# A change to a kernel

A Trainium2 kernel in raw Bass. Each change is traced through the code before it is run; then its result is given, and at the end why.

## The inputs

From the reference program:

~~~python
kernel_name = 'mk_xattn_ffn_d1_seqx_r2_7ed6f2'
~~~

The reference program's inputs, by name, type and shape:

~~~text
x: float32 [16, 224, 512]
ctx_1024: float32 [16, 750, 512]
L0_xattn_Wq: float32 [512, 512]
L0_xattn_Wk: float32 [512, 512]
L0_xattn_Wv: float32 [512, 512]
L0_xattn_Wo: float32 [512, 512]
L0_ffn_W_sw: float32 [512, 8]
L0_ffn_b_sw: float32 [8]
L0_ffn_W1: float32 [8, 512, 2048]
L0_ffn_b1: float32 [8, 2048]
L0_ffn_W2: float32 [8, 2048, 512]
L0_ffn_b2: float32 [8, 512]
~~~

## The kernel

This version passes the check below. Parts that the changes do not touch are left out, as marked.

~~~python
from contextlib import ExitStack
import concourse.bass as bass
from concourse import mybir
ALU = mybir.AluOpType
ACT = mybir.ActivationFunctionType
AX_X = mybir.AxisListType.X
F32 = mybir.dt.float32
F32R = mybir.dt.float32r
BF16 = mybir.dt.bfloat16
I32 = mybir.dt.int32
U32 = mybir.dt.uint32
P = 128
EPS = 1e-5
STRETCH = 2.0 ** 0.5 / 1.41421
NOWHERE = 65536.0
C_ID, C_LOW, C_ONE, C_BASE, C_RANK, C_TOK, C_END = 0, 128, 240, 352, 368, 384, 386
def wait_alone(eng, sem, count, settled):
    if not isinstance(count, int):
        count = eng.compute_val(count)
        eng.wait_ge(settled, 1)
    eng.wait_ge(sem, count)
def later(eng, sem, count):
    if not (isinstance(count, int) and count <= 0):
        eng.wait_ge(sem, count)
MID_LINKS = 37
class Links:
    def __init__(self, eng, sem):
        self.eng, self.sem, self.base, self.n = eng, sem, 0, 0
# ... lines 29 to 31 left out
    def count(self):
        return self.base + self.n
    def done(self):
        self.eng.wait_ge(self.sem, self.count())
class Shapes:
    def __init__(self, x, ctx_t, w1, w2):
        self.B, self.L, self.D = x.shape
        self.S = ctx_t.shape[3]
# ... lines 40 to 45 left out
        self.TP = 112
        self.NT = self.L // self.TP
        self.KC = self.D // P
        self.SP = 125
        self.NS = self.S // self.SP
        self.G = self.H // 4
        self.HALF = self.S // 2
        self.ROW = 2 * self.D + 4
def attention_phase(nc, sh, x, ctx_t, wk_t, wv_t, wq_t, wo_t, w_sw, b_sw, consts, slots, out):
    B, L, D, S, KC, G, NS, TP, NT = sh.B, sh.L, sh.D, sh.S, sh.KC, sh.G, sh.NS, sh.TP, sh.NT
    SP, HALF, HD, ROW, E, CAP, T = sh.SP, sh.HALF, sh.HD, sh.ROW, sh.E, sh.CAP, sh.T
    NI = G * NS
    SCALE = float(HD) ** -0.5
    KQ = 12 * 16
    with ExitStack() as ctx:
        def sb(name, shape, dt=F32):
            return ctx.enter_context(nc.sbuf_tensor(name, shape, dt))
        def sem(name):
            return ctx.enter_context(nc.semaphore(name))
        ps_s = ctx.enter_context(nc.psum_tensor("ps_scores", [P, 2, 2, 512], F32))
        ps_o = ctx.enter_context(nc.psum_tensor("ps_o", [P, 512], F32))
        ps_a = ctx.enter_context(nc.psum_tensor("ps_a", [P, 512], F32))
        ps_b = ctx.enter_context(nc.psum_tensor("ps_b", [P, 512], F32))
        ps_c = ctx.enter_context(nc.psum_tensor("ps_c", [P, 512], F32))
        w_hl = {n: sb(f"w{n}_hl", [P, 2, KC, D], F32R) for n in "kvqo"}
# ... lines 71 to 77 left out
        raw = sb("ctx_raw", [P, 2, S])
        ctx_hl = sb("ctx_hl", [P, 2, KC, S], F32R)
        v_sb = sb("v_sb", [P, NS, D])
        kq_hl = sb("kq_hl", [P, 2, 2, 4 * L], F32R)
        k_st = sb("k_st", [P, 2, 4, S], F32R)
        q_st = sb("q_st", [P, 4, G, L], F32R)
# ... lines 84 to 92 stand in the diff
        mv1 = sb("mv1", [TP, NT, 2])
        mv2 = sb("mv2", [TP, NT, 2])
        var1 = sb("var1", [TP, NT])
        var2 = sb("var2", [TP, NT])
        rstd1 = sb("rstd1", [TP, NT])
# ... lines 98 to 107 left out
        posb = sb("posb", [TP, NT, E])
        eoff = sb("eoff", [TP, NT, E])
        cum = sb("cum", [TP, E])
        red = sb("red", [TP, 12, NT])
        slot_i = sb("slot_i", [TP, NT], I32)
# ... lines 113 to 119 stand in the diff
        qst_in = sem("qst_in")
        sent = sem("sent")
        k_proj, v_proj, q_proj = sem("k_proj"), sem("v_proj"), sem("q_proj")
        xn_turned, wo_out, x2_turned = sem("xn_turned"), sem("wo_out"), sem("x2_turned")
        logits_out, pos_out = sem("logits_out"), sem("pos_out")
        scores_out, pv_out = sem("scores_out"), sem("pv_out")
        w_hi, w_lo = sem("w_hi"), sem("w_lo")
        ctx_hi, ctx_lo = sem("ctx_hi"), sem("ctx_lo")
        k_hi, k_lo, q_hi, q_lo = sem("k_hi"), sem("k_lo"), sem("q_hi"), sem("q_lo")
        xnt_hi, xnt_lo, o_hi, o_lo = sem("xnt_hi"), sem("xnt_lo"), sem("o_hi"), sem("o_lo")
        x2t_hi, x2t_lo = sem("x2t_hi"), sem("x2t_lo")
        v_ready, probs_ready = sem("v_ready"), sem("probs_ready")
        router_sig = sem("router_sig")
        prep, mhalf_set = sem("prep"), sem("mhalf_set")
        cleared = sem("cleared")
        var1_ready, var2_ready = sem("var1_ready"), sem("var2_ready")
        rstd1_ready, rstd2_ready = sem("rstd1_ready"), sem("rstd2_ready")
        xn_ready, x2_ready, xn2_ready = sem("xn_ready"), sem("x2_ready"), sem("xn2_ready")
        z_ready, hot_ready, rows_ready = sem("z_ready"), sem("hot_ready"), sem("rows_ready")
        dve_link, pool_link = sem("dve_link"), sem("pool_link")
# ... lines 140 to 152 stand in the diff
            if not (isinstance(count, int) and count <= 0):
                hold(eng, s, count)
        def x_rows(b):
            return x[b].rearrange("(i p) d -> p i d", p=TP)
        block = ctx.enter_context(nc.Block())
# ... lines 158 to 210 stand in the diff
            body(B - 1, last=True)
        @block.gpsimd
        def _(pool):
            link = Links(pool, pool_link)
# ... lines 215 to 224 stand in the diff
                hold(pool, pool_link, link.count())
                nc.gpsimd.tensor_tensor(rstd[:], var[:], mhalf[:], ALU.pow).then_inc(done, 1)
            def scatter(r):
                hold(pool, rows_ready, r + 1)
                for i in range(NT):
                    nc.gpsimd.indirect_dma_start(
                        out=slots, out_offset=bass.IndirectOffsetOnAxis(ap=slot_i[:, i:i + 1].bitcast(U32), axis=0),
                        in_=rows[:, i, :], in_offset=None, bounds_check=T - 1, oob_is_err=False).then_inc(sent, 16)
                for i in range(NT):
                    nc.gpsimd.indirect_dma_start(
                        out=out, out_offset=bass.IndirectOffsetOnAxis(ap=drop_i[:, i:i + 1].bitcast(U32), axis=0),
                        in_=xn2[:, i, :], in_offset=None, bounds_check=T - 1, oob_is_err=False).then_inc(sent, 16)
# ... lines 237 to 239 left out
            hold(pool, cleared, 2)
            n = T // TP // 4
            for q in range(4):
                dst = slots[q * n * TP:(q + 1) * n * TP, :].rearrange("(i p) c -> p i c", p=TP)
                pool.dma_start(dst, rows[:, 0:1, :].broadcast_to([TP, n, ROW])).then_inc(sent, 16)
            def body(b, first=False, last=False):
# ... lines 246 to 253 stand in the diff
            assert link.n == 2
            with pool.Fori(1, B - 1) as b:
                link.base, link.n = 2 * b, 0
                body(b)
            link.base, link.n = 2 * (B - 1), 0
            body(B - 1, last=True)
            inverse_std(var2_ready, rstd2_ready, mv2, var2, rstd2, B - 1)
            scatter(B - 1)
            hold(pool, sent, 64 * (B + 1))
        @block.scalar
# ... lines 264 to 292 stand in the diff
                nc.scalar.activation(probs[0:SP, i % 3].rearrange("p (a h) l -> p a (h l)", a=2),
                                     ps_s[0:SP, i % 2, :, 0:2 * L], ACT.Sigmoid).then_inc(probs_ready, 1)
            def attended(b, g):
                act.wait_ge(pv_out, NI * b + NS * (g + 1))
                nc.scalar.copy(o_hl[:, 0, g, :], ps_o[:, 0:L]).then_inc(o_hi, 1)
            def router(r):
# ... lines 299 to 317 stand in the diff
                    if i in (2, 5, 8, 11):
# ... lines 319 to 334 stand in the diff
            v = nc.vector
            link = Links(dve, dve_link)
            def less(dst, whole, hi, scale=None):
                if scale is None:
# ... lines 339 to 352 stand in the diff
                for i in range(NT):
                    link(v.bn_stats(st[:, i, :], src(i)))
                hold(dve, dve_link, link.count())
                for i in range(NT):
                    ins = v.bn_aggr(mv[:, i, :], st[:, i, :])
                    if i < NT - 1:
# ... lines 359 to 366 stand in the diff
                                    ALU.subtract, ALU.mult).then_inc(xn_ready, 1)
# ... lines 368 to 375 stand in the diff
                less(tok_hl[:, 1, :, cols], source[:, 0:KC * TP].rearrange("p (c t) -> p c t", t=TP),
                     tok_hl[:, 0, :, cols]).then_inc(done, 1)
# ... lines 378 to 393 stand in the diff
            def norm2(r):
                dve.wait_ge(rstd2_ready, r + 1)
                for i in range(NT):
                    v.tensor_scalar(xn2[:, i, :], rows[:, i, D:2 * D], mv2[:, i, 0:1], rstd2[:, i:i + 1],
                                    ALU.subtract, ALU.mult).then_inc(xn2_ready, 1)
# ... lines 399 to 404 left out
            def choose(r, bank):
# ... lines 406 to 420 left out
                v.tensor_tensor(hot16[:], cand[:], wide(best), ALU.is_equal).then_inc(hot_ready, 1)
                link(v.tensor_tensor(hot[:], cand[:], wide(best), ALU.is_equal))
            def scale_tokens(r):
# ... lines 424 to 442 left out
            def place_tokens(r, bank):
# ... lines 444 to 461 left out
                link(v.tensor_copy(rows[:, :, 2 * D].bitcast(I32), token))
                link(v.tensor_scalar(token, token, float(L), None, ALU.add))
                link(v.tensor_tensor(xn2[:, 0, :], rows[:, 0, 0:D], rows[:, 0, D:2 * D], ALU.add))
                link.done()
                v.tensor_tensor(xn2[:, 1, :], rows[:, 1, 0:D], rows[:, 1, D:2 * D], ALU.add).then_inc(rows_ready, 1)
# ... lines 467 to 477 stand in the diff
            v.tensor_copy(sw_hl[:, :, 0:E], sw_raw[:]).then_inc(prep, 1)
            dve.wait_ge(prep, 4)
            less(sw_hl[:, :, E:2 * E], sw_raw[:], sw_hl[:, :, 0:E]).then_inc(prep, 1)
            v.tensor_copy(low16[:], cst[0:TP, C_LOW:C_LOW + TP]).then_inc(prep, 1)
            v.tensor_copy(one16[:], cst[0:TP, C_ONE:C_ONE + TP]).then_inc(prep, 1)
            def body(b, first=False, last=False):
                k_split(b, 0, 0)
                k_split(b, 0, 1)
# ... lines 486 to 524 stand in the diff
                link.base, link.n = start + MID_LINKS * (b - 1), 0
                body(b)
# ... lines 527 to 541 stand in the diff
            def project_k(b, g, h, part=None):
                bank = k_bank(g, h)
                chunks = range(KC) if part is None else ((0,), (1, 2), (3,))[part]
                for k in chunks:
                    if g == 0 and h == 0:
                        pe.wait_ge(ctx_lo, 4 * b + k + 1)
                    for n, (a, c) in enumerate(three):
                        last = mm(bank[:, 0:HALF + 1], w_hl["k"][:, a, k, g * P:(g + 1) * P],
                                  ctx_hl[:, c, k, h * (HALF - 1):h * (HALF - 1) + HALF + 1],
                                  start=(k == 0 and n == 0), stop=(k == KC - 1 and n == 2))
                if part in (None, 2):
                    last.then_inc(k_proj, 1)
            def project_v(b, t):
                for k in range(KC):
                    for n, (a, c) in enumerate(three):
# ... lines 557 to 569 stand in the diff
                        last = mm(bank[0:TP, :], o_hl[:, a, g, i * TP:(i + 1) * TP], w_hl["o"][:, c, g, :],
                                  start=(g == 0 and n == 0), stop=(g == G - 1 and n == 2))
                last.then_inc(wo_out, 1)
            def turn(src, i, bank, done):
                for k in range(KC):
                    last = nc.tensor.transpose(bank[:, k * TP:(k + 1) * TP], src[:, i, k * P:(k + 1) * P], ident)
                last.then_inc(done, 1)
            def scores(b, i):
                g, t = divmod(i, NS)
                if t == 0:
                    pe.wait_ge(kst_in[g % 2], KQ * (2 * b + g // 2 + 1))
                if i == 0:
                    pe.wait_ge(qst_in, KQ * (b + 1))
# ... lines 583 to 588 left out
            def attend(b, i):
                g, t = divmod(i, NS)
                if i == 0:
                    pe.wait_ge(v_ready, NS * (b + 1))
# ... lines 593 to 600 left out
            def route(r, bank):
                pe.wait_ge(x2t_lo, 2 * r + 2)
                for i in range(NT):
                    for k in range(KC):
                        for a in (0, 1):
                            last = mm(bank[0:TP, i * P:(i + 1) * P], tok_hl[:, a, k, i * TP:(i + 1) * TP],
                                      sw_hl[:, k, :], start=(k == 0 and a == 0), stop=(k == KC - 1 and a == 1))
                last.then_inc(logits_out, 1)
            def count(r, bank):
                pe.wait_ge(hot_ready, r + 1)
                mm(bank[0:TP, 0:E], low16[:], hot16[:, 0, :], start=True, stop=True)
                mm(bank[0:TP, E:2 * E], low16[:], hot16[:, 1, :], start=True, stop=False)
# ... lines 613 to 689 stand in the diff
                attend(b, NI - 1)
# ... lines 691 to 708 stand in the diff
    NF = FC // P
    FT = CH * NF
    with ExitStack() as ctx:
        def sb(name, shape, dt=F32):
            return ctx.enter_context(nc.sbuf_tensor(name, shape, dt))
        def sem(name):
            return ctx.enter_context(nc.semaphore(name))
# ... lines 716 to 733 left out
        cst_in = sem("cst_in2")
# ... lines 735 to 745 left out
        def hold(eng, s, count):
            wait_alone(eng, s, count, b1_scaled)
# ... lines 748 to 754 left out
        def _(sp):
# ... lines 756 to 761 left out
            def load_slots(e):
                after(sp, xs_turned, KC * e)
                sp.dma_start(xs_in[:], slot_rows(e)[:, :, 0:D]).then_inc(xs_in_s, 16)
            def load_residual(e):
                after(sp, res_ready, 2 * e)
                sp.dma_start(res[:], slot_rows(e)[:, :, D:ROW]).then_inc(res_in, 16)
                sp.dma_start(b2_sb[:, 0, :], b2[e].partition_broadcast(TP)).then_inc(b2_in, 16)
            load_slots(0)
            sp.dma_start(idt[:], consts[0:TP, C_ID:C_ID + TP]).then_inc(cst_in, 16)
            sp.dma_start(b1_sb[:], b1).then_inc(cst_in, 16)
# ... lines 772 to 774 left out
            def body(e, last=False):
                for c in range(4, CH):
                    load_chunk(e, c)
                    if c == 5 and not last:
                        load_slots(e + 1)
                if not last:
                    for c in range(4):
                        load_chunk(e + 1, c)
                    load_residual(e + 1)
# ... lines 784 to 787 left out
        def _(pool):
# ... lines 789 to 799 left out
            def body(e, first=False):
                split_w2(e, 0)
                split_w2(e, 1)
                if not first:
                    store(e - 1)
                hold(pool, res_in, 16 * (e + 1))
                hold(pool, b2_in, 16 * (e + 1))
                if not first:
                    hold(pool, stored, 16 * NST * e)
                nc.gpsimd.tensor_copy(tok[:], res[:, :, D].bitcast(I32)).then_inc(res_ready, 1)
                nc.gpsimd.tensor_tensor(res_b[:], res[:, :, 0:D], b2_sb[:, 0:1, :].broadcast_to([TP, NST, D]),
                                        ALU.add).then_inc(res_ready, 1)
                for c in range(2, CH):
                    split_w2(e, c)
# ... lines 814 to 819 left out
        def _(act):
            act.wait_ge(cst_in, 32)
            nc.scalar.activation(b1s[:], b1_sb[:], ACT.Copy, scale=STRETCH).then_inc(b1_scaled, 1)
            act.wait_ge(b1_scaled, 1)
            def split_w1(e, c):
# ... lines 825 to 827 left out
                nc.scalar.copy(w1_hl[:, c % 2, 0], w1_raw[:, c % 4]).then_inc(w1_hi, 1)
            def split_slots(e):
                for k in range(KC):
                    act.wait_ge(xs_turned, KC * e + k + 1)
                    nc.scalar.copy(xs_hl[:, 0, k, :], ps_h[:, k, 0:CAP]).then_inc(xs_hi, 1)
# ... lines 833 to 839 left out
            def body(e, last=False):
                for c in range(CH):
                    if not (last and c == CH - 1):
                        split_w1(e + (c + 1) // CH, (c + 1) % CH)
                    for f in (NF * c, NF * c + 1):
                        gelu(e, f)
                    if c == CH - 1 and not last:
                        split_slots(e + 1)
# ... lines 848 to 854 left out
        def _(dve):
            v = nc.vector
            def less(dst, whole, hi):
                return v.tensor_tensor(dst, whole, hi.bitcast(F32), ALU.subtract)
            def split_w1(e, c):
                dve.wait_ge(w1_hi, CH * e + c + 1)
                less(w1_hl[:, c % 2, 1], w1_raw[:, c % 4], w1_hl[:, c % 2, 0]).then_inc(w1_lo, 1)
            def split_w2(e, c):
                dve.wait_ge(w2_hi, CH * e + c + 1)
                less(w2_hl[:, c % 2, 1], w2_raw[:, c % 4], w2_hl[:, c % 2, 0]).then_inc(w2_lo, 1)
            def split_slots(e):
                for k in range(KC):
                    dve.wait_ge(xs_hi, KC * e + k + 1)
                    less(xs_hl[:, 1, k, :], ps_h[:, k, 0:CAP], xs_hl[:, 0, k, :]).then_inc(xs_lo, 1)
# ... lines 869 to 881 left out
            def body(e, first=False, last=False):
                for c in range(CH):
                    if not (last and c == CH - 1):
                        split_w1(e + (c + 1) // CH, (c + 1) % CH)
                    split_w2(e, c)
                    for f in (NF * c, NF * c + 1):
                        split_hidden(e, f)
                    if c == 0 and not first:
                        results(e - 1)
                    if c == CH - 1 and not last:
                        split_slots(e + 1)
# ... lines 893 to 900 left out
        def _(pe):
            mm = nc.tensor.matmul
# ... lines 903 to 937 left out
            def body(e, last=False):
                for c in range(CH - 2):
                    hidden(e, c + 1)
                    outputs(e, c)
                hidden(e, CH - 1)
                outputs(e, CH - 2, (0,))
                if not last:
                    turn_slots(e + 1)
                outputs(e, CH - 2, (1,))
                if not last:
                    hidden(e + 1, 0)
                outputs(e, CH - 1)
# ... lines 950 to 974 left out
def kernel(x, ctx_1024, L0_xattn_Wq, L0_xattn_Wk, L0_xattn_Wv, L0_xattn_Wo, L0_ffn_W_sw, L0_ffn_b_sw,
# ... lines 976 to 979 left out
    B, L, D = x.shape
    S = ctx_1024.shape[1]
    E, _, F = L0_ffn_W1.shape
    KC, CH = D // P, F // 256
# ... lines 984 to 1005 left out
~~~

## The check

Each version is built for the chip and then run in the instruction-level simulator with its race detector on. The run must end, and the outputs must be finite and agree with the reference within bounds. A version can fail by a data race, a semaphore race, a deadlock, NaN or inf, wrong values, a read of memory that it has not written, or a refusal by the build. The simulator fills memory that was never written with NaN and refuses most reads of bytes that still belong to an earlier tile. The race detector takes semaphore waits and drains, with what follows from them, as order. Queue order serves between TensorE's matmuls and transposes, except in the row-tile case below; on another engine it does not order a compute instruction's write after an earlier compute instruction's read, whatever the distance. It also counts as data races, when nothing orders them, two engines on one PSUM bank and 32-partition quadrant, reads included; two matmuls from different row tiles of one tiling mode into one bank and quadrant; and two Pool instructions in which different Q7 cores both read or both write the same 16 partitions, the cores being counted from each operand's start partition. A wait on an engine's compute instruction covers its earlier compute instructions. Most reads of SBUF or PSUM bytes last written under another tensor's name are refused, padding included.

## Change 1, to the kernel above

~~~diff
--- before.py
+++ after.py
@@ -84,9 +84,12 @@
         probs = sb("probs", [P, 3, 4, L])
         tok_hl = sb("tok_hl", [P, 2, KC, L], F32R)
         o_hl = sb("o_hl", [P, 2, G, L], F32R)
-        x_in = sb("x_in", [TP, NT, D])
-        x_res = sb("x_res", [TP, NT, D])
-        rows = sb("rows", [TP, NT, ROW])
+        x_in_all = sb("x_in", [P, NT, D])
+        x_in = x_in_all[0:TP]
+        x_res_all = sb("x_res", [P, NT, D])
+        x_res = x_res_all[0:TP]
+        rows_all = sb("rows", [P, NT, ROW])
+        rows = rows_all[0:TP]
         xn2 = sb("xn2", [TP, NT, D])
         st1 = sb("st1", [TP, NT, 6])
         st2 = sb("st2", [TP, NT, 6])
@@ -113,7 +116,7 @@
         drop_i = sb("drop_i", [TP, NT], I32)
         cst_in = sem("cst_in")
         w_in = [sem(f"w_in{i}") for i in range(4)]
-        raw_in = [sem("raw_in0"), sem("raw_in1")]
+        raw_in = [sem(f"raw_in{k}") for k in range(4)]
         x_in_s = sem("x_in_s")
         xres_in = sem("xres_in")
         kst_in = [sem("kst_in0"), sem("kst_in1")]
@@ -140,13 +143,23 @@
         ident = cst[0:TP, C_ID:C_ID + TP]
         three = ((0, 0), (0, 1), (1, 0))
         w_order = (("k", wk_t), ("v", wv_t), ("q", wq_t), ("o", wo_t))
-        w_tmp = (v_sb[:, 0:4, :], probs[:, :, :, :].rearrange("p a h l -> p (a h l)")[:, 0:KC * D].rearrange("p (c d) -> p c d", d=D))
+        def as_weights(t, dims):
+            return t.rearrange(f"p {dims} -> p ({dims})")[:, 0:KC * D].rearrange("p (c d) -> p c d", d=D)
+        w_tmp = (v_sb[:, 0:4, :], as_weights(probs[:], "a b c"), as_weights(rows_all[:], "a b"),
+                 as_weights(probs[:], "a b c"))
+        K_BUF, Q_BUF = (0, 0, 1, 0), 1
+        def ctx_raw(k):
+            return raw[:, k, :] if k < 2 else (x_in_all, x_res_all)[k - 2][:].rearrange("p i d -> p (i d)")[:, 0:S]
         def k_bank(g, h):
-            return ((ps_a, ps_b), (ps_b, ps_c), (ps_b, ps_c), (ps_a, ps_b))[g][h]
+            return ((ps_a, ps_b), (ps_b, ps_c), (ps_b, ps_a), (ps_c, ps_a))[g][h]
         def v_bank(t):
-            return (ps_c, ps_a, ps_b, ps_b, ps_c, ps_a)[t]
-        def q_bank(i):
-            return (ps_c, ps_a)[i]
+            return (ps_b, ps_c, ps_a, ps_a, ps_b, ps_c)[t]
+        def turn_bank(b, i):
+            return ((ps_a, ps_b) if isinstance(b, int) and b == 0 else (ps_b, ps_c))[i]
+        def q_bank(b, i):
+            return ((ps_c, ps_a) if isinstance(b, int) and b == 0 else (ps_a, ps_b))[i]
+        x2_bank = (ps_a, ps_c)
+        o_bank = (ps_c, ps_a)
         def hold(eng, s, count):
             wait_alone(eng, s, count, mhalf_set)
         def after(eng, s, count):
@@ -158,53 +171,58 @@
         @block.sync
         def _(sp):
             sp.dma_start(w_tmp[0], wk_t).then_inc(w_in[0], 16)
-            sp.dma_start(raw[:, 0, :], ctx_t[0, 0]).then_inc(raw_in[0], 16)
-            sp.dma_start(raw[:, 1, :], ctx_t[0, 1]).then_inc(raw_in[1], 16)
-            sp.dma_start(x_in[:], x_rows(0)).then_inc(x_in_s, 16)
+            for k in range(KC):
+                sp.dma_start(ctx_raw(k), ctx_t[0, k]).then_inc(raw_in[k], 16)
+            sp.dma_start(w_tmp[1], wv_t).then_inc(w_in[1], 16)
+            sp.dma_start(w_tmp[2], wq_t).then_inc(w_in[2], 16)
             sp.dma_start(cst[:], consts).then_inc(cst_in, 16)
-            sp.dma_start(w_tmp[1], wv_t).then_inc(w_in[1], 16)
             sp.dma_start(sw_raw[:], w_sw).then_inc(cst_in, 16)
             sp.dma_start(bsw[:], b_sw.partition_broadcast(TP)[:, None, :].broadcast_to([TP, NT, E])).then_inc(cst_in, 16)
-            for k in (2, 3):
-                hold(sp, ctx_lo, k - 1)
-                sp.dma_start(raw[:, k % 2, :], ctx_t[0, k]).then_inc(raw_in[k % 2], 16)
-            for n in (2, 3):
-                hold(sp, w_lo, n - 1)
-                sp.dma_start(w_tmp[n % 2], w_order[n][1]).then_inc(w_in[n], 16)
+            hold(sp, ctx_lo, 3)
+            sp.dma_start(x_in, x_rows(0)).then_inc(x_in_s, 16)
+            hold(sp, w_lo, 2)
+            sp.dma_start(w_tmp[3], wo_t).then_inc(w_in[3], 16)
             def stack_k(b, g):
                 hold(sp, k_lo, 8 * b + 2 * g + 2)
                 after(sp, scores_out, NI * b + NS * (g - 1))
                 for j in range(4):
                     for s, part in enumerate((0, 0, 1)):
                         sp.dma_start(k_st[32 * s:32 * s + 32, g % 2, j, :].bitcast(F32),
-                                     kq_hl[32 * j:32 * j + 32, g % 2, part, 0:S].bitcast(F32)).then_inc(kst_in[g % 2], 16)
+                                     kq_hl[32 * j:32 * j + 32, K_BUF[g], part, 0:S].bitcast(F32)).then_inc(kst_in[g % 2], 16)
             def stack_q(b):
                 hold(sp, q_lo, 2 * b + 2)
                 after(sp, scores_out, NI * b)
                 for j in range(4):
                     for s, part in enumerate((0, 1, 0)):
                         sp.dma_start(q_st[32 * s:32 * s + 32, j, :, :].rearrange("p g l -> p (g l)").bitcast(F32),
-                                     kq_hl[32 * j:32 * j + 32, 0, part, :].bitcast(F32)).then_inc(qst_in, 16)
+                                     kq_hl[32 * j:32 * j + 32, Q_BUF, part, :].bitcast(F32)).then_inc(qst_in, 16)
             def body(b, last=False, first=False):
+                if not first:
+                    stack_q(b)
+                stack_k(b, 0)
                 if not last:
                     for k in (0, 1):
-                        hold(sp, ctx_lo, 4 * b + k + 3)
-                        sp.dma_start(raw[:, k, :], ctx_t[b + 1, k]).then_inc(raw_in[k], 16)
-                stack_k(b, 0)
+                        hold(sp, ctx_lo, 4 * b + k + 1)
+                        sp.dma_start(ctx_raw(k), ctx_t[b + 1, k]).then_inc(raw_in[k], 16)
+                    hold(sp, ctx_lo, 4 * b + 3)
+                    hold(sp, xn_turned, 2 * b + 2)
+                    sp.dma_start(x_in, x_rows(b + 1)).then_inc(x_in_s, 16)
+                if first:
+                    stack_q(b)
+                else:
+                    hold(sp, x2_ready, 2 * b)
+                if not last:
+                    hold(sp, ctx_lo, 4 * b + 4)
+                    sp.dma_start(ctx_raw(3), ctx_t[b + 1, 3]).then_inc(raw_in[3], 16)
                 stack_k(b, 1)
+                stack_k(b, 2)
                 if not last:
-                    hold(sp, xn_turned, 2 * b + 2)
-                    sp.dma_start(x_in[:], x_rows(b + 1)).then_inc(x_in_s, 16)
-                stack_q(b)
-                stack_k(b, 2)
+                    hold(sp, xn_turned, 2 * b + 4)
+                    sp.dma_start(ctx_raw(2), ctx_t[b + 1, 2]).then_inc(raw_in[2], 16)
                 stack_k(b, 3)
                 if not last:
-                    for k in (2, 3):
-                        hold(sp, ctx_lo, 4 * b + k + 3)
-                        sp.dma_start(raw[:, k - 2, :], ctx_t[b + 1, k]).then_inc(raw_in[k - 2], 16)
-                if not first:
-                    hold(sp, x2_ready, 2 * b)
-                sp.dma_start(x_res[:], x_rows(b)).then_inc(xres_in, 16)
+                    hold(sp, ctx_lo, 4 * b + 8)
+                sp.dma_start(x_res, x_rows(b)).then_inc(xres_in, 16)
             body(0, first=True)
             with sp.Fori(1, B - 1) as b:
                 body(b)
@@ -215,10 +233,10 @@
             nc.gpsimd.memset(mhalf[:], -0.5).then_inc(mhalf_set, 1)
             def split_hi(b):
                 for k in range(KC):
-                    hold(pool, raw_in[k % 2], 16 * (2 * b + k // 2 + 1))
+                    hold(pool, raw_in[k], 16 * (b + 1))
                     if k == 0:
                         after(pool, k_proj, 8 * b)
-                    nc.gpsimd.tensor_copy(ctx_hl[:, 0, k, :], raw[:, k % 2, :]).then_inc(ctx_hi, 1)
+                    nc.gpsimd.tensor_copy(ctx_hl[:, 0, k, :], ctx_raw(k)).then_inc(ctx_hi, 1)
             def inverse_std(ready, done, mv, var, rstd, n):
                 hold(pool, ready, n + 1)
                 link(nc.gpsimd.tensor_scalar(var[:], mv[:, :, 1], EPS, None, ALU.add))
@@ -246,8 +264,8 @@
                 if not first:
                     inverse_std(var2_ready, rstd2_ready, mv2, var2, rstd2, b - 1)
                 if not last:
+                    inverse_std(var1_ready, rstd1_ready, mv1, var1, rstd1, b + 1)
                     split_hi(b + 1)
-                    inverse_std(var1_ready, rstd1_ready, mv1, var1, rstd1, b + 1)
                 if not first:
                     scatter(b - 1)
             body(0, first=True)
@@ -264,29 +282,32 @@
         def _(act):
             for n, (name, _) in enumerate(w_order):
                 act.wait_ge(w_in[n], 16)
-                nc.scalar.copy(w_hl[name][:, 0], w_tmp[n % 2]).then_inc(w_hi, 1)
+                nc.scalar.copy(w_hl[name][:, 0], w_tmp[n]).then_inc(w_hi, 1)
             def k_split(b, g, h):
                 if h == 0:
-                    later(act, kst_in[g % 2], KQ * (2 * b + g // 2))
-                    if g == 2:
+                    if g == 0:
+                        later(act, kst_in[1], KQ * 2 * b)
+                    elif g == 1:
+                        act.wait_ge(kst_in[0], KQ * (2 * b + 1))
+                    elif g == 2:
                         act.wait_ge(qst_in, KQ * (b + 1))
+                    else:
+                        act.wait_ge(kst_in[1], KQ * (2 * b + 1))
                 act.wait_ge(k_proj, 8 * b + 2 * g + h + 1)
                 bank = k_bank(g, h)
-                nc.scalar.copy(kq_hl[:, g % 2, 0, h * HALF:(h + 1) * HALF], bank[:, h:h + HALF]).then_inc(k_hi, 1)
+                nc.scalar.copy(kq_hl[:, K_BUF[g], 0, h * HALF:(h + 1) * HALF], bank[:, h:h + HALF]).then_inc(k_hi, 1)
             def turned(b, i, source, done, sem_in):
                 act.wait_ge(sem_in, 2 * b + i + 1)
                 dst = tok_hl[:, 0, :, i * TP:(i + 1) * TP]
                 nc.scalar.copy(dst, source[:, 0:KC * TP].rearrange("p (c t) -> p c t", t=TP)).then_inc(done, 1)
             def values(b, t):
                 act.wait_ge(v_proj, NS * b + t + 1)
-                if isinstance(b, int) and b == 0 and t < 4:
-                    act.wait_ge(w_lo, 3)
                 nc.scalar.copy(v_sb[0:SP, t, :], v_bank(t)[0:SP, :]).then_inc(v_ready, 1)
             def queries(b, i):
                 act.wait_ge(q_proj, 2 * b + i + 1)
-                if i == 0:
-                    act.wait_ge(kst_in[0], KQ * (2 * b + 1))
-                nc.scalar.activation(kq_hl[:, 0, 0, 2 * L * i:2 * L * (i + 1)], q_bank(i)[:, 0:2 * L],
+                if i == 0 and not (isinstance(b, int) and b == 0):
+                    act.wait_ge(kst_in[0], KQ * 2 * b)
+                nc.scalar.activation(kq_hl[:, Q_BUF, 0, 2 * L * i:2 * L * (i + 1)], q_bank(b, i)[:, 0:2 * L],
                                      ACT.Copy, scale=SCALE).then_inc(q_hi, 1)
             def sigmoid(b, i):
                 act.wait_ge(scores_out, NI * b + i + 1)
@@ -299,19 +320,20 @@
                 act.wait_ge(z_ready, r + 1)
                 nc.scalar.activation(sgp[:], zed[:], ACT.Sigmoid).then_inc(router_sig, 1)
                 nc.scalar.activation(sgn[:], zed[:], ACT.Sigmoid, scale=-1.0).then_inc(router_sig, 1)
-            def body(b, first=False):
-                for g in (0, 1):
-                    k_split(b, g, 0)
-                    k_split(b, g, 1)
-                turned(b, 0, ps_a, xnt_hi, xn_turned)
-                turned(b, 1, ps_b, xnt_hi, xn_turned)
+            def body(b, first=False, last=False):
+                k_split(b, 0, 0)
+                k_split(b, 0, 1)
                 for t in (0, 1, 2):
                     values(b, t)
-                queries(b, 0)
-                queries(b, 1)
+                k_split(b, 1, 0)
+                k_split(b, 1, 1)
                 for t in (3, 4, 5):
                     values(b, t)
                 if first:
+                    for i in range(NT):
+                        turned(0, i, turn_bank(0, i), xnt_hi, xn_turned)
+                    for i in range(2):
+                        queries(0, i)
                     act.wait_ge(w_lo, 4)
                 for i in range(NI):
                     sigmoid(b, i)
@@ -319,16 +341,21 @@
                         k_split(b, 2 + i // 6, (i // 3) % 2)
                     if i in (7, 13, 19):
                         attended(b, i // 6 - 1)
-                    if not first and i in (14, 16):
-                        turned(b - 1, i // 16, (ps_c, ps_a)[i // 16], x2t_hi, x2_turned)
-                    if not first and i == 20:
+                    if not first and i in (0, 1):
+                        turned(b - 1, i, x2_bank[i], x2t_hi, x2_turned)
+                    if not first and i == 9:
                         router(b - 1)
+                    if not last and i in (12, 13):
+                        turned(b + 1, i - 12, turn_bank(b + 1, i - 12), xnt_hi, xn_turned)
+                    if not last and i in (15, 17):
+                        queries(b + 1, i // 17)
                 attended(b, G - 1)
             body(0, first=True)
-            with act.Fori(1, B) as b:
+            with act.Fori(1, B - 1) as b:
                 body(b)
-            turned(B - 1, 0, ps_b, x2t_hi, x2_turned)
-            turned(B - 1, 1, ps_c, x2t_hi, x2_turned)
+            body(B - 1, last=True)
+            turned(B - 1, 0, ps_c, x2t_hi, x2_turned)
+            turned(B - 1, 1, ps_b, x2t_hi, x2_turned)
             router(B - 1)
         @block.vector
         def _(dve):
@@ -339,14 +366,11 @@
                     return v.tensor_tensor(dst, whole, hi.bitcast(F32), ALU.subtract)
                 return v.scalar_tensor_tensor(out=dst, in0=whole, scalar=scale, in1=hi.bitcast(F32),
                                               op0=ALU.mult, op1=ALU.subtract)
-            v.memset(rows[:, 0, 0:2 * D], 0.0).then_inc(cleared, 1)
-            v.memset(rows[:, 0, 2 * D:ROW].bitcast(I32), int(NOWHERE)).then_inc(cleared, 1)
             v.memset(cum[:], 0.0).then_inc(prep, 1)
-            v.memset(rows[:, 1, 2 * D:ROW].bitcast(I32), 0).then_inc(prep, 1)
-            def split_lo(b):
-                for k in range(KC):
+            def split_lo(b, chunks=range(KC)):
+                for k in chunks:
                     dve.wait_ge(ctx_hi, 4 * b + k + 1)
-                    less(ctx_hl[:, 1, k, :], raw[:, k % 2, :], ctx_hl[:, 0, k, :]).then_inc(ctx_lo, 1)
+                    less(ctx_hl[:, 1, k, :], ctx_raw(k), ctx_hl[:, 0, k, :]).then_inc(ctx_lo, 1)
             def norm_stats(src, st, mv, ready, waits=()):
                 for s, c in waits:
                     later(dve, s, c)
@@ -359,8 +383,9 @@
                         link(ins)
                     else:
                         ins.then_inc(ready, 1)
+            def norm1_stats(b):
+                norm_stats(lambda i: x_in[:, i, :], st1, mv1, var1_ready, ((x_in_s, 16 * (b + 1)),))
             def norm1(b):
-                norm_stats(lambda i: x_in[:, i, :], st1, mv1, var1_ready, ((x_in_s, 16 * (b + 1)),))
                 dve.wait_ge(rstd1_ready, b + 1)
                 for i in range(NT):
                     v.tensor_scalar(x_in[:, i, :], x_in[:, i, :], mv1[:, i, 0:1], rstd1[:, i:i + 1],
@@ -368,8 +393,8 @@
             def k_split(b, g, h):
                 dve.wait_ge(k_hi, 8 * b + 2 * g + h + 1)
                 cols = slice(h * HALF, (h + 1) * HALF)
-                less(kq_hl[:, g % 2, 1, cols], k_bank(g, h)[:, h:h + HALF],
-                     kq_hl[:, g % 2, 0, cols]).then_inc(k_lo, 1)
+                less(kq_hl[:, K_BUF[g], 1, cols], k_bank(g, h)[:, h:h + HALF],
+                     kq_hl[:, K_BUF[g], 0, cols]).then_inc(k_lo, 1)
             def turned(b, i, source, ready, done):
                 dve.wait_ge(ready, 2 * b + i + 1)
                 cols = slice(i * TP, (i + 1) * TP)
@@ -378,16 +403,16 @@
             def queries(b, i):
                 dve.wait_ge(q_hi, 2 * b + i + 1)
                 cols = slice(2 * L * i, 2 * L * (i + 1))
-                less(kq_hl[:, 0, 1, cols], q_bank(i)[:, 0:2 * L], kq_hl[:, 0, 0, cols], SCALE).then_inc(q_lo, 1)
+                less(kq_hl[:, Q_BUF, 1, cols], q_bank(b, i)[:, 0:2 * L], kq_hl[:, Q_BUF, 0, cols], SCALE).then_inc(q_lo, 1)
             def attended(b, g):
                 dve.wait_ge(o_hi, G * b + g + 1)
                 less(o_hl[:, 1, g, :], ps_o[:, 0:L], o_hl[:, 0, g, :]).then_inc(o_lo, 1)
-            def residual(r, i):
+            def residual(r, i, banks=o_bank):
                 if i == 0:
                     dve.wait_ge(sent, 64 * (r + 1))
                     dve.wait_ge(xres_in, 16 * (r + 1))
                 dve.wait_ge(wo_out, 2 * r + i + 1)
-                v.tensor_tensor(rows[:, i, D:2 * D], (ps_c, ps_a)[i][0:TP, 0:D], x_res[:, i, :],
+                v.tensor_tensor(rows[:, i, D:2 * D], banks[i][0:TP, 0:D], x_res[:, i, :],
                                 ALU.add).then_inc(x2_ready, 1)
             def norm2_stats(r):
                 norm_stats(lambda i: rows[:, i, D:2 * D], st2, mv2, var2_ready, ((x2_ready, 2 * r + 2),))
@@ -467,11 +492,17 @@
             split_lo(0)
             dve.wait_ge(w_hi, 1)
             less(w_hl["k"][:, 1], w_tmp[0], w_hl["k"][:, 0]).then_inc(w_lo, 1)
+            norm1_stats(0)
             norm1(0)
             for n in (1, 2, 3):
                 name = w_order[n][0]
                 dve.wait_ge(w_hi, n + 1)
-                less(w_hl[name][:, 1], w_tmp[n % 2], w_hl[name][:, 0]).then_inc(w_lo, 1)
+                less(w_hl[name][:, 1], w_tmp[n], w_hl[name][:, 0]).then_inc(w_lo, 1)
+                if name == "q":
+                    dve.wait_ge(w_lo, 3)
+                    v.memset(rows[:, 0, 0:2 * D], 0.0).then_inc(cleared, 1)
+                    v.memset(rows[:, 0, 2 * D:ROW].bitcast(I32), int(NOWHERE)).then_inc(cleared, 1)
+                    v.memset(rows[:, 1, 2 * D:ROW].bitcast(I32), 0).then_inc(prep, 1)
             dve.wait_ge(cst_in, 48)
             v.memset(sw_hl[:].bitcast(I32), 0).then_inc(prep, 1)
             dve.wait_ge(prep, 3)
@@ -486,39 +517,47 @@
                 if not first:
                     residual(b - 1, 0)
                     residual(b - 1, 1)
+                    norm2_stats(b - 1)
+                    if not last:
+                        norm1_stats(b + 1)
+                    norm2(b - 1)
+                    if not last:
+                        norm1(b + 1)
                 k_split(b, 1, 0)
                 k_split(b, 1, 1)
-                turned(b, 0, ps_a, xnt_hi, xnt_lo)
-                turned(b, 1, ps_b, xnt_hi, xnt_lo)
-                if not first:
-                    norm2_stats(b - 1)
-                queries(b, 0)
-                queries(b, 1)
-                if not first:
-                    norm2(b - 1)
+                if first:
+                    for i in range(NT):
+                        turned(0, i, turn_bank(0, i), xnt_hi, xnt_lo)
+                    for i in range(2):
+                        queries(0, i)
+                    norm1_stats(1)
+                    norm1(1)
+                else:
+                    turned(b - 1, 0, x2_bank[0], x2t_hi, x2t_lo)
                 k_split(b, 2, 0)
+                if not first:
+                    turned(b - 1, 1, x2_bank[1], x2t_hi, x2t_lo)
                 k_split(b, 2, 1)
                 attended(b, 0)
+                if not first:
+                    choose(b - 1, ps_b)
                 k_split(b, 3, 0)
+                if not first:
+                    scale_tokens(b - 1)
                 k_split(b, 3, 1)
+                if not last:
+                    turned(b + 1, 0, turn_bank(b + 1, 0), xnt_hi, xnt_lo)
                 attended(b, 1)
-                if not first:
-                    turned(b - 1, 0, ps_c, x2t_hi, x2t_lo)
-                    turned(b - 1, 1, ps_a, x2t_hi, x2t_lo)
                 if not last:
-                    split_lo(b + 1)
-                if not first:
-                    choose(b - 1, ps_b)
+                    turned(b + 1, 1, turn_bank(b + 1, 1), xnt_hi, xnt_lo)
+                    split_lo(b + 1, (0, 1))
+                    queries(b + 1, 0)
+                    split_lo(b + 1, (2, 3))
+                    queries(b + 1, 1)
                 attended(b, 2)
-                if not first:
-                    scale_tokens(b - 1)
-                if not last:
-                    norm1(b + 1)
                 if not first:
                     place_tokens(b - 1, ps_c)
                 attended(b, 3)
-            links = []
-            links.append(link.n)
             body(0, first=True)
             start = link.n
             with dve.Fori(1, B - 1) as b:
@@ -527,15 +566,15 @@
                 assert link.n == MID_LINKS, link.n
             link.base, link.n = start + MID_LINKS * (B - 2), 0
             body(B - 1, last=True)
-            residual(B - 1, 0)
-            residual(B - 1, 1)
+            residual(B - 1, 0, (ps_b, ps_a))
+            residual(B - 1, 1, (ps_b, ps_a))
             norm2_stats(B - 1)
             norm2(B - 1)
-            turned(B - 1, 0, ps_b, x2t_hi, x2t_lo)
-            turned(B - 1, 1, ps_c, x2t_hi, x2t_lo)
+            turned(B - 1, 0, ps_c, x2t_hi, x2t_lo)
+            turned(B - 1, 1, ps_b, x2t_hi, x2t_lo)
             choose(B - 1, ps_a)
             scale_tokens(B - 1)
-            place_tokens(B - 1, ps_b)
+            place_tokens(B - 1, ps_c)
         @block.tensor
         def _(pe):
             mm = nc.tensor.matmul
@@ -557,13 +596,15 @@
                         last = mm(v_bank(t)[0:SP, :], ctx_hl[:, a, k, t * SP:(t + 1) * SP], w_hl["v"][:, c, k, :],
                                   start=(k == 0 and n == 0), stop=(k == KC - 1 and n == 2))
                 last.then_inc(v_proj, 1)
-            def project_q(b, i):
-                for g in (2 * i, 2 * i + 1):
+            def project_q(b, i, parts=(0, 1)):
+                for part in parts:
+                    g = 2 * i + part
                     for k in range(KC):
                         for n, (a, c) in enumerate(three):
-                            last = mm(q_bank(i)[:, (g % 2) * L:(g % 2 + 1) * L], w_hl["q"][:, a, k, g * P:(g + 1) * P],
+                            last = mm(q_bank(b, i)[:, part * L:(part + 1) * L], w_hl["q"][:, a, k, g * P:(g + 1) * P],
                                       tok_hl[:, c, k, :], start=(k == 0 and n == 0), stop=(k == KC - 1 and n == 2))
-                last.then_inc(q_proj, 1)
+                if 1 in parts:
+                    last.then_inc(q_proj, 1)
             def project_o(r, i, bank):
                 for g in range(G):
                     for n, (a, c) in enumerate(three):
@@ -613,77 +654,95 @@
                 mm(bank[0:TP, E:2 * E], one16[:], hot16[:, 0, :], start=False, stop=True)
                 mm(bank[0:TP, 2 * E:3 * E], one16[:], hot16[:, 0, :], start=True, stop=False)
                 mm(bank[0:TP, 2 * E:3 * E], one16[:], hot16[:, 1, :], start=False, stop=True).then_inc(pos_out, 1)
-            def body(b, first=False):
+            def body(b, first=False, last=False):
                 if first:
                     pe.wait_ge(w_lo, 1)
+                else:
+                    pe.wait_ge(q_lo, 2 * b + 1)
                 project_k(b, 0, 0)
+                if not first:
+                    pe.wait_ge(q_lo, 2 * b + 2)
                 project_k(b, 0, 1)
                 if not first:
                     pe.wait_ge(o_lo, G * b)
-                    project_o(b - 1, 0, ps_c)
+                    project_o(b - 1, 0, o_bank[0])
                     pe.wait_ge(k_lo, 8 * b + 1)
-                    project_o(b - 1, 1, ps_a)
+                    project_o(b - 1, 1, o_bank[1])
+                else:
+                    pe.wait_ge(w_lo, 2)
                 pe.wait_ge(k_lo, 8 * b + 2)
+                project_v(b, 0)
+                if not first:
+                    pe.wait_ge(x2_ready, 2 * b - 1)
+                project_v(b, 1)
+                if not first:
+                    pe.wait_ge(x2_ready, 2 * b)
+                project_v(b, 2)
+                pe.wait_ge(v_ready, NS * b + 1)
                 project_k(b, 1, 0)
-                if not first:
-                    pe.wait_ge(x2_ready, 2 * b - 1)
+                pe.wait_ge(v_ready, NS * b + 2)
                 project_k(b, 1, 1)
-                if first:
-                    pe.wait_ge(k_lo, 1)
-                    pe.wait_ge(cst_in, 48)
-                else:
-                    pe.wait_ge(x2_ready, 2 * b)
-                pe.wait_ge(xn_ready, 2 * b + 1)
-                turn(x_in, 0, ps_a, xn_turned)
-                pe.wait_ge(k_lo, 8 * b + 3)
-                pe.wait_ge(xn_ready, 2 * b + 2)
-                turn(x_in, 1, ps_b, xn_turned)
-                if first:
-                    pe.wait_ge(w_lo, 2)
-                pe.wait_ge(k_lo, 8 * b + 4)
-                project_v(b, 0)
-                pe.wait_ge(xnt_lo, 2 * b + 1)
-                project_v(b, 1)
-                pe.wait_ge(xnt_lo, 2 * b + 2)
-                project_v(b, 2)
-                if first:
-                    pe.wait_ge(w_lo, 3)
-                pe.wait_ge(v_ready, NS * b + 1)
-                project_q(b, 0)
-                pe.wait_ge(v_ready, NS * b + 2)
-                project_q(b, 1)
                 pe.wait_ge(v_ready, NS * b + 3)
                 project_v(b, 3)
-                pe.wait_ge(q_lo, 2 * b + 1)
+                pe.wait_ge(k_lo, 8 * b + 3)
                 project_v(b, 4)
-                pe.wait_ge(q_lo, 2 * b + 2)
+                pe.wait_ge(k_lo, 8 * b + 4)
                 project_v(b, 5)
+                if first:
+                    pe.wait_ge(cst_in, 48)
+                    for i in range(NT):
+                        pe.wait_ge(xn_ready, i + 1)
+                        pe.wait_ge(v_ready, 4 + i)
+                        turn(x_in, i, turn_bank(0, i), xn_turned)
+                    pe.wait_ge(w_lo, 3)
+                    pe.wait_ge(v_ready, 6)
+                    pe.wait_ge(xnt_lo, 2)
+                    project_q(0, 0)
+                    project_q(0, 1)
                 for i in range(NI):
                     scores(b, i)
-                    if i < 12:
+                    if not first:
                         if i == 0:
                             pe.wait_ge(v_ready, NS * b + 4)
+                            pe.wait_ge(xn2_ready, 2 * b - 1)
+                            turn(xn2, 0, x2_bank[0], x2_turned)
+                            pe.wait_ge(v_ready, NS * b + 5)
+                        if i == 1:
+                            pe.wait_ge(v_ready, NS * b + 6)
+                            pe.wait_ge(xn2_ready, 2 * b)
+                            turn(xn2, 1, x2_bank[1], x2_turned)
                         if i == 3:
-                            pe.wait_ge(v_ready, NS * b + 5)
+                            pe.wait_ge(x2t_lo, 2 * b - 1)
                         if i == 6:
-                            pe.wait_ge(v_ready, NS * b + 6)
-                        if i == 9:
                             pe.wait_ge(k_lo, 8 * b + 5)
+                            route(b - 1, ps_b)
+                    elif i == 3:
+                        pe.wait_ge(q_lo, 2)
+                    if i == 9:
+                        pe.wait_ge(k_lo, 8 * b + 6)
+                    if i < 12:
                         project_k(b, 2 + i // 6, (i // 3) % 2, i % 3)
-                    if not first:
+                    if not last:
+                        if i == 12:
+                            if first:
+                                pe.wait_ge(k_lo, 5)
+                            else:
+                                pe.wait_ge(hot_ready, b)
+                            pe.wait_ge(xn_ready, 2 * b + 3)
+                            turn(x_in, 0, turn_bank(b + 1, 0), xn_turned)
+                        if i == 13:
+                            pe.wait_ge(k_lo, 8 * b + 7)
+                            pe.wait_ge(xn_ready, 2 * b + 4)
+                            turn(x_in, 1, turn_bank(b + 1, 1), xn_turned)
                         if i == 14:
-                            pe.wait_ge(k_lo, 8 * b + 6)
-                            pe.wait_ge(xn2_ready, 2 * b - 1)
-                            turn(xn2, 0, ps_c, x2_turned)
-                        if i == 16:
+                            pe.wait_ge(k_lo, 8 * b + 8)
+                            pe.wait_ge(xnt_lo, 2 * b + 4)
+                        if 14 <= i < 18:
+                            project_q(b + 1, (i - 14) // 2, (i % 2,))
+                    if not first and i == 18:
+                        if last:
                             pe.wait_ge(k_lo, 8 * b + 7)
-                            pe.wait_ge(xn2_ready, 2 * b)
-                            turn(xn2, 1, ps_a, x2_turned)
-                        if i == 17:
-                            pe.wait_ge(k_lo, 8 * b + 8)
-                            route(b - 1, ps_b)
-                        if i == 22:
-                            count(b - 1, ps_c)
+                        count(b - 1, ps_c)
                     if i >= 2:
                         attend(b, i - 2)
                 attend(b, NI - 2)
@@ -691,18 +750,20 @@
             body(0, first=True)
             pe.wait_ge(w_lo, 4)
             pe.wait_ge(prep, 7)
-            with pe.Fori(1, B) as b:
+            with pe.Fori(1, B - 1) as b:
                 body(b)
+            body(B - 1, last=True)
             r = B - 1
+            pe.wait_ge(k_lo, 8 * B)
             pe.wait_ge(o_lo, G * B)
-            project_o(r, 0, ps_c)
+            project_o(r, 0, ps_b)
             project_o(r, 1, ps_a)
             pe.wait_ge(xn2_ready, 2 * r + 1)
-            turn(xn2, 0, ps_b, x2_turned)
+            turn(xn2, 0, ps_c, x2_turned)
             pe.wait_ge(xn2_ready, 2 * r + 2)
-            turn(xn2, 1, ps_c, x2_turned)
+            turn(xn2, 1, ps_b, x2_turned)
             route(r, ps_a)
-            count(r, ps_b)
+            count(r, ps_c)
 def expert_phase(nc, sh, w1, w2, b1, b2, consts, slots, out):
     D, KC, TP, ROW, E, CAP, T, CH, FC = sh.D, sh.KC, sh.TP, sh.ROW, sh.E, sh.CAP, sh.T, sh.CH, sh.FC
     NST = CAP // TP
~~~

### Trace

1. Hunks, in order.
 - `x_in`, `x_res`, `rows` become 112-partition slices of 128-partition tensors. `raw_in` has four semaphores.
 - `w_tmp` uses v_sb, probs, rows_all, probs. `ctx_raw(2)` and `ctx_raw(3)` live in x_in_all and x_res_all. `K_BUF=(0,0,1,0)`, `Q_BUF=1`. Bank maps change.
 - sync: new load order and holds. Pool: `ctx_raw`, and var1 inverse before `split_hi`.
 - scalar: `k_split` waits, the `w_lo` 3 wait removed from `values`, turns and queries for b+1 moved into body b, loop to B-1.
 - vector: memsets of rows moved after the q split, reordered body, new tail banks.
 - tensor: bank waits rewritten, `project_q` in halves, body(B-1) peeled, new tail.

2. Shapes. TP=112, NT=2 give L=224. SP=125 and six `v_bank` entries give S=750. G=4, KC=4, D=512. x_in_all holds 1024 floats per partition against 750. rows_all holds 2·1028=2056 against KC·D=2048, and probs 2688. Per-partition sizes are unchanged, so space does not grow. Every overlay is a view of one tensor, so the name rule is kept.

3. Weights. Does probs take wo while wv is still read? `hold(sp, w_lo, 2)` follows the v split, itself after `w_hi` 2; both readers are done. Sigmoid's first probs write follows `act.wait_ge(w_lo, 4)`. v_sb holds wk; with the wait in `values` removed, the order comes from `v_proj`, since PE waited `w_lo` 1 and 2 before `project_v(0,0)`.

4. Rows as wq staging. The memsets stand behind `dve.wait_ge(w_lo, 3)`, after the scalar copy (`w_hi` 3) and the subtraction. Pool's slot DMAs hold `cleared` 2. `prep`: cum 1, rows 2, sw_hl 3, so `wait_ge(prep, 3)` still means all three; the total of 7 stands. Could the later `cleared` starve `norm1(0)`? The Pool assertion `link.n == 2` needs one inverse before body(0), and that place precedes `hold(pool, cleared, 2)`; its text is left out, but the count leaves no other place.

5. x_in_all. Batch 0: chunk 2 is loaded, `hold(sp, ctx_lo, 3)`, then x_rows(0). Body b loads x_rows(b+1) after `ctx_lo` 4b+3 and `xn_turned` 2b+2, and chunk 2 of b+1 after `xn_turned` 2b+4. The turn waited `xn_ready`, so `norm1` and its statistics are complete. For b=0 these are 3, 2, 4; for b=1: 7, 4, 6. The alternation is strict.

6. x_res_all. Chunk 3 of b+1 loads after `x2_ready` 2b and `ctx_lo` 4b+4. x_rows(b) follows `ctx_lo` 4b+8, the split of that chunk. In the last body `x2_ready` 2(B-1) precedes the load, and chunk 3 of B-1 was consumed before x_rows(B-2) arrived. Raw 0 and 1 reload after `ctx_lo` 4b+1 and 4b+2. Each `raw_in[k]` has one DMA in flight, so 16(b+1) is unambiguous, in line with the Trainium skill's DMA page, which asks for one semaphore per in-flight slot.

7. kq_hl. Buffer 0 holds g=0, 1, 3: g=1 waits `kst_in[0]` KQ(2b+1), g=3 waits `kst_in[1]` KQ(2b+1), the next g=0 waits `kst_in[1]` KQ·2(b+1). Buffer 1 holds q then g=2: g=2 waits `qst_in` KQ(b+1), and queries of b+1 wait `kst_in[0]` KQ·2(b+1). No later stack can add to a pending count, since each needs `k_lo` or `q_lo` from after the waiter. k_st[0] reload needs `scores_out` 24b-6, exactly g=2 of b-1.

8. PSUM, middle body.
 - K00 ps_a and K01 ps_b wait `q_lo` 2b+1, 2b+2.
 - `project_o` to ps_c waits `o_lo` 4b; `attended(b-1,3)` follows `place_tokens` on the vector queue, so count's ps_c read is covered. The second, ps_a, waits `k_lo` 8b+1.
 - v0 ps_b: `k_lo` 8b+2; v1 ps_c and v2 ps_a: `x2_ready` 2b-1, 2b.
 - K10 ps_b, K11 ps_c, v3 ps_a: `v_ready` +1, +2, +3; v4, v5: `k_lo` 8b+3, 8b+4.
 - x2 turns to ps_a, ps_c: `v_ready` +4, +6; K20 ps_b: +5. K21 ps_a: `x2t_lo` 2b-1. Route ps_b: `k_lo` 8b+5. K30 ps_c: route's `x2t_lo` 2b. K31 ps_a: `k_lo` 8b+6.
 - x turns ps_b, ps_c: `hot_ready` b, `k_lo` 8b+7. Queries ps_a, ps_b: `k_lo` 8b+8, `xnt_lo` 2b+4. Count ps_c: that same `xnt_lo`.

9. PSUM, ends. Body 0: turns on ps_a, ps_b wait `v_ready` 4, 5; queries on ps_c, ps_a wait `v_ready` 6 and `xnt_lo` 2; K21 waits `q_lo` 2. At i=12 ps_b needs `k_lo` 5. Last body: count waits `k_lo` 8b+7. Tail: ps_b, ps_a after `k_lo` 8B and `o_lo` 4B; turns ps_c, ps_b after `xn2_ready`; route ps_a; count ps_c after `x2t_lo`. Scalar and vector name the same banks.

10. Do the `project_q` halves spoil each other? The second start clears the bank's written bits, not data (the PSUM page of the Trainium skill), and the first half's group is closed, in other columns. Finite and right.

11. tok_hl carries both x and x2. The scalar x write at i=12 waits `xn_turned`, whose turn follows route on PE; the x2 write waits `x2_turned`, behind `project_q`. TensorE completes matmuls in program order. Covered.

12. Deadlock. Vector's `norm1_stats(b+1)` needs x_rows(b+1), issued after `stack_k(b,0)`, which needs only `k_lo` 8b+2, already given. Pool's body needs var2 then var1, in vector order. Scalar's router at i=9 needs `choose`, which needs `attended(b,0)` (scalar i=7) and route (PE i=6). PE i=12 needs `hot_ready`; i=14 needs scalar's i=13 turn, possible once PE attends 11 at i=13. `split_lo` chunks 2, 3 need chunk 2, loaded after PE's i=13 turn and `stack_k(b,2)`, itself after `scores_out` 24b+6. `scores` 18 needs `stack_k(b,3)`, after `k_lo` 8b+8. No cycle appears.

13. Same-engine reuse. Does `norm1_stats(b+1)` overwrite mv1 under `norm1(b)`? Its `x_in_s` wait goes back through `xn_turned` to `xn_ready`. mv2 is covered through residual's `wo_out`, and xn2 by `sent` 64b. MID_LINKS keeps 37, since each body keeps the same helpers. With `norm1` gone from between `scale_tokens` and `place_tokens`, the two meet directly, as the tail already has them; their inner waits are left out.

14. No fault found. The riskiest access is chunk 2 written over x_in, closed by `hold(sp, xn_turned, 2 * b + 4)`; next is the x turn into ps_b, closed by `pe.wait_ge(hot_ready, b)`. Left-out router lines remain the main uncertainty. The forecast is a pass.

Verdict before the run: it passes the check (chance of passing: 82 in 100).

### Result

The version passed the check.

## Why change 1 passed

A near version failed with a data race:

~~~text
RaceCondition: Single-core race (core 0)
WRITE(x_in) without proper synchronization with prior op WRITE(x_in) that updates raw_in2 to 16, but this WRITE only waited on raw_in2 >= 0. Both are SDMA packets (numbered per (queue, engine) ring, over the whole run, in the order their producers registered them): prior is packets on HWDGE queue of SP (qSPDynamicHW) engines 0,1,2,3,4,5,6,7,8,9,10,11,12,13,14,15 (#3 on engine 0); current is packets on HWDGE queue of SP (qSPDynamicHW) engines 0,1,2,3,4,5,6,7,8,9,10,11,12,13,14,15 (#6 on engine 0): the two DMAs spray these bytes over their engines differently (or the simulator does not know whic [cut]
[cut]
~~~

From that version to this one:

~~~diff
--- before.py
+++ after.py
@@ -175,9 +175,10 @@
                 sp.dma_start(ctx_raw(k), ctx_t[0, k]).then_inc(raw_in[k], 16)
             sp.dma_start(w_tmp[1], wv_t).then_inc(w_in[1], 16)
-            sp.dma_start(x_in, x_rows(0)).then_inc(x_in_s, 16)
             sp.dma_start(w_tmp[2], wq_t).then_inc(w_in[2], 16)
             sp.dma_start(cst[:], consts).then_inc(cst_in, 16)
             sp.dma_start(sw_raw[:], w_sw).then_inc(cst_in, 16)
             sp.dma_start(bsw[:], b_sw.partition_broadcast(TP)[:, None, :].broadcast_to([TP, NT, E])).then_inc(cst_in, 16)
+            hold(sp, ctx_lo, 3)
+            sp.dma_start(x_in, x_rows(0)).then_inc(x_in_s, 16)
             hold(sp, w_lo, 2)
             sp.dma_start(w_tmp[3], wo_t).then_inc(w_in[3], 16)
~~~

The easiest place to break is `x_in_all`, which first stages context chunk 2 (`ctx_raw(2)`) and then takes `x_rows(0)`. Both DMAs are issued from SP. The Trainium skill's DMA page says that sharing a queue does not order a DMA after an earlier DMA's write; only the completion semaphore does. `hold(sp, ctx_lo, 3)` closes this. The third `ctx_lo` increment is the `less` on `ctx_raw(2)`, behind `ctx_hi` 3, which is Pool's copy behind `hold(pool, raw_in[k], 16 * (b + 1))`, here `raw_in2` at 16. The write thus follows both the landing of chunk 2 and its two readers.

The near version issued `x_rows(0)` right after `wv_t`, with no hold. Its message names two writes of `x_in`, the later having waited only on `raw_in2 >= 0`. Numbered from 0, chunk 2 is SP's DMA 3 and that `x_rows(0)` its DMA 6, consistent with the message's #3 and #6. The different spray likely comes from 128 against 112 partitions: 8 and 7 per engine. The same early write was also unordered against the readers of chunk 2; the part of the message shown does not name that. In the kernel before the change, `x_in` had its own bytes, so an early load was harmless.

On a chip. No chip run of this version is shown, and a pass in the simulator leaves that open.

The trace in hindsight. The forecast was right. Step 5 decided it: it names `hold(sp, ctx_lo, 3)` before `x_rows(0)` and runs the later alternation as 3, 2, 4 and 7, 4, 6, which recount correctly. Step 12 is false in "which needs only `k_lo` 8b+2": `stack_k(b, 0)` also waits `scores_out` 24b-6, as step 7 says. Step 13 is false in "the two meet directly": in a middle body `k_split(b, 3, 1)`, two `attended`, two `turned`, `split_lo` and `queries` stand between `scale_tokens` and `place_tokens`. Steps 4, 12 and 13 lean on left-out lines: the first inverse, where `z_ready` is raised, and the inner waits. The pass settles these doubts for the simulator.

To carry over. When a buffer gains a second use as a DMA staging area, check that the first load of the new tenant waits on the last reader of the old one before the loop starts too, since one queue does not order a DMA's write after an earlier DMA's write.
